# A change to a kernel

A Trainium2 kernel in raw Bass. Each change is traced through the code before it is run; then its result is given, and at the end why.

## The inputs

From the reference program:

~~~python
kernel_name = 'mk_gnn_preln_d4_gnn_r32_f04e7c'
~~~

The reference program's inputs, by name, type and shape:

~~~text
x: float32 [3125, 256]
src: int32 [50000]
dst: int32 [50000]
edge_attr_64: float32 [50000, 64]
edge_type_8: int32 [50000]
edge_weight: float32 [50000]
L0_gnn_weight: float32 [8, 256, 256]
L0_gnn_h_bias: float32 [256]
L0_gnn_loop_weight: float32 [256, 256]
L1_gnn_W1_self: float32 [256, 512]
L1_gnn_W1_neigh: float32 [256, 512]
L1_gnn_b1: float32 [512]
L1_gnn_W2_pool: float32 [512, 512]
L1_gnn_b2_pool: float32 [512]
L1_gnn_W2_self: float32 [512, 512]
L1_gnn_W2_neigh: float32 [512, 512]
L1_gnn_b2: float32 [512]
L1_gnn_W3_neigh: float32 [512, 512]
L1_gnn_b3: float32 [512]
L1_gnn_W4_self: float32 [512, 512]
L1_gnn_W4_neigh: float32 [512, 512]
L1_gnn_b4: float32 [512]
L1_gnn_W_fc: float32 [512, 256]
L1_gnn_b_fc: float32 [256]
L2_gnn_weight: float32 [256, 256]
L3_gnn_weight: float32 [320, 256]
L3_gnn_bias: float32 [256]
~~~

## The kernel

This version passes the check below. Parts that the changes do not touch are left out, as marked.

~~~python
from contextlib import ExitStack
import numpy as np
import concourse.bass as bass
from concourse import mybir
F32 = mybir.dt.float32
BF16 = mybir.dt.bfloat16
I32 = mybir.dt.int32
ALU = mybir.AluOpType
ACT = mybir.ActivationFunctionType
P = 128
UN = 5
def build_gnn(nc, x_in, src_in, dst_in, attr_in, type_in, weight_in,
# ... lines 13 to 20 left out
    T = 5 * (-(-N // (P * 5)))
# ... lines 22 to 29 left out
    GB = 8
    ROUNDS = 2 * GB * (-(-(E // P + T) // (2 * GB)))
    RI = ROUNDS // (2 * GB)
# ... lines 33 to 35 left out
    RC = ROUNDS + CAP
# ... lines 37 to 53 left out
    GROUPS = [range(p, min(p + 4, T - 5)) for p in range(0, T - 5, 4)] + [range(T - 5, T - 2), range(T - 2, T)]
# ... lines 55 to 60 left out
    with ExitStack() as ctx:
# ... lines 62 to 157 left out
        ps_m = ctx.enter_context(nc.psum_tensor("ps_m", [P, HID], F32))
# ... lines 159 to 222 left out
        def rest(i):
# ... lines 224 to 246 left out
        def ready_at(q):
            return 16 * (q + 1) + 8 if q < T - 1 else ROUNDS
# ... lines 249 to 266 left out
        def group_of(p):
            return next(j for j, g in enumerate(GROUPS) if p in g)
# ... lines 269 to 271 left out
        SUMS5 = (len(GROUPS) - 2) * T
        assert GROUPS[-2] == range(T - 5, T - 2) and GROUPS[-1] == range(T - 2, T)
# ... lines 274 to 294 left out
        ds = sems("ds", "bias part1 rest part2 part3 used mm out rows sent")
        block_in = [sem(f"block_in{b}") for b in range(NB)]
        ranked = [sem(f"ranked{b}") for b in range(NB)]
        L = {"t0": sems("t0", f"{made} out kept sent0 sent1"), "tm": sems("tm", "kept"),
             "thp": sems("thp", f"{made} out"), "tv": sems("tv", "turned lhs mm part1 rest part2 part3 sums made"),
             "t2": sems("t2", "turned lhs mm out"),
             "ro": sems("ro", "rows turned lhs mm part1 rest part2 part3 sums made out")}
# ... lines 302 to 314 left out
        PER_PASS = GB + ROUNDS
# ... lines 316 to 414 left out
        def _(sp):
# ... lines 416 to 522 left out
            for j, group in enumerate(GROUPS[:-2]):
# ... lines 524 to 720 left out
        def _(act):
# ... lines 722 to 858 left out
            def second(k):
                act.wait_ge(ds["rest"], k + 1)
                act.activation(part(1, 1, some_of(k)), rest(k), ACT.Copy).then_inc(ds["part2"], 1)
# ... lines 862 to 891 left out
                act.activation(tile_in[:, t % 2, 0:D], acc256[:, t, :], ACT.Identity, scale=rdeg[:, t:t + 1])\
                    .then_inc(S["in"], 1)
            def pool_turned(t):
                act.wait_ge(S["turned"], t + 1)
                act.activation(H[:, t, :], ps_T[t % 2][:, :], ACT.Copy).then_inc(S["lhs"], 1)
            def pool_out(t):
                act.wait_ge(S["mm"], t + 1)
                act.activation(acc512[:, POOL_AT[t], :], ps_o[t % 4][:, :], ACT.Relu).then_inc(S["out"], 1)
            pool_in(0)
            pool_in(1)
            pool_turned(0)
            for t in range(T):
                if t + 1 < T:
                    pool_turned(t + 1)
                if t + 2 < T:
                    pool_in(t + 2)
                pool_out(t)
            S = L["tv"]
            def second3(q):
                act.wait_ge(S["rest"], q + 1)
                act.activation(set_part(q, 1), set_rest(q), ACT.Copy).then_inc(S["part2"], 1)
            act.wait_ge(kept, 16)
            act.wait_ge(ea["sum"], T)
            def own(q):
                act.wait_ge(L["thp"]["mm"], T + q - DIRECT + 1)
                act.activation(H[:, tile_at(q), :], ps_o[q % 5][:, :], ACT.Copy).then_inc(L["thp"]["out"], 1)
            for q in range(T):
                for ahead in AHEAD[q] if q < DIRECT else ():
                    own(ahead)
                t = tile_at(q)
                w(act, S["mm"], q - 1)
                act.wait_ge(S["turned"], q + 1)
                act.activation(tile_T[:, q % 2, :], ps_m[:, :], ACT.Copy).then_inc(S["lhs"], 1)
                if q >= SET_RING:
                    act.wait_ge(S["sums"], (set_of(q - SET_RING) + 1) * T)
                act.wait_ge(S["mm"], q + 1)
                act.activation(acc512[:, t, :], ps_T[q % 2][:, :], ACT.Copy)
                act.activation(set_part(q, 0), ps_T[q % 2][:, :], ACT.Copy).then_inc(S["part1"], 1)
                second3(q)
            def second4(t):
                act.wait_ge(ds["rest"], TI + t + 1)
                act.activation(part(4, 1, t), rest4(t), ACT.Copy).then_inc(ds["part2"], 1)
            for t in range(T):
                act.wait_ge(ds["rows"], t + 1)
                act.activation(part(4, 0, t), H[:, t, D:2 * D], ACT.Copy).then_inc(ds["part1"], 1)
                if t:
                    second4(t - 1)
            second4(T - 1)
            act.wait_ge(pr["norm"], 1)
            act.activation(normtmp[:, :, :], normtmp[:, :, :], ACT.Sqrt).then_inc(pr["norm"], 1)
            S = L["t2"]
            def row2(t):
                act.wait_ge(ln_ready, LN + TI + t)
                act.activation(H[:, t, 0:D], x[:, t, :], ACT.Relu, bias=nmr[:, t:t + 1], scale=rstd[:, t:t + 1]).then_inc(S["out"], 1)
            for t in range(T):
                act.wait_ge(ln_var, LN + TI + t)
                act.activation(std[:, t:t + 1], std[:, t:t + 1], ACT.Sqrt).then_inc(ln_std, 1)
                if t not in (0, HALF_T):
                    row2(t - 1)
                if t in (HALF_T - 1, T - 1):
                    row2(t)
            S = L["tv"]
            for c in range(-(-T // 4)):
                n = min(4, T - 4 * c)
                w(act, S["mm"], T + 4 * (c - 1))
                act.wait_ge(S["turned"], T + c + 1)
                act.activation(tile_T[0:DE, c % 2, 0:n * P], ps_T[c % 2][0:DE, 0:n * P], ACT.Copy).then_inc(S["lhs"], 1)
            S = L["ro"]
            def second6(q):
                act.wait_ge(S["rest"], q + 1)
                act.activation(last_part(q, 1), last_rest(q), ACT.Copy).then_inc(S["part2"], 1)
            def root6(q):
                t = tile_at(q)
                act.wait_ge(ln_var, LN + TI + T + q)
                act.activation(std[:, t:t + 1], std[:, t:t + 1], ACT.Sqrt).then_inc(ln_std, 1)
            def summed_turned(q):
                act.wait_ge(L["t2"]["turned"], q + 1)
                act.activation(tile_T[:, q % 2, D:2 * D], ps_m[:, 0:D], ACT.Copy).then_inc(L["t2"]["lhs"], 1)
            def rows6(q):
                t = tile_at(q)
# ... lines 972 to 978 stand in the diff
                if q >= RING:
                    act.wait_ge(S["sums"], (group_of(q - RING) + 1) * T)
                act.wait_ge(S["mm"], q + 1)
                act.activation(H[:, t, 0:D], ps_m[:, D:2 * D], ACT.Copy)
                act.activation(last_part(q, 0), ps_m[:, D:2 * D], ACT.Copy).then_inc(S["part1"], 1)
# ... lines 984 to 991 stand in the diff
                    summed_turned(q + 1)
            second6(T - 1)
        @block.tensor
        def _(pe):
            pe.wait_ge(pr["const"], 8)
            def turn(S, T_, s, widths, n_in=1):
                pe.wait_ge(S["in"], (T_ + 1) * n_in)
                for k, width in enumerate(widths):
                    mm = pe.transpose(ps_T[s][0:width, k * P:(k + 1) * P], tile_in[:, s, k * P:k * P + width], ident[:, :])
                mm.then_inc(S["turned"], 1)
            def count(step, s, first):
                pe.wait_ge(pr["hot"], HOT0 + step * 2 + 2)
                for c in range(HC):
                    mm = pe.matmul(ps_m[0:T, 0:P], hi_hot[:, s, c, :], lo_hot[:, s, c, :],
                                   start=first and c == 0, stop=c == HC - 1, skip_group_check=True)
                mm.then_inc(pr["hist"], 1)
            S = L["t0"]
            def turn0(t, s, ago=2):
                w(pe, S["lhs"], t + 1 - ago)
                turn(S, t, s, [P] * KD)
            def multiply0(t, s, beside={}):
                if isinstance(t, int) and t == 0:
                    pe.wait_ge(ld["loopw"], 1)
                pe.wait_ge(S["lhs"], t + 1)
                for c in range(4):
                    w(pe, S["out"], (t - 1) * 4 + c + 1)
                    for k in range(KD):
                        mm = pe.matmul(ps_o[c][:, :], tile_T[:, s, k * P:(k + 1) * P], w0[:, k, c * HID:(c + 1) * HID],
                                       start=k == 0, stop=k == KD - 1)
                    mm.then_inc(S["mm"], 1)
                    if c in beside:
                        beside[c]()
                w(pe, S["kept"], t)
                for k in range(KD):
                    pe.matmul(ps_o[4][:, 0:D], tile_T[:, s, k * P:(k + 1) * P], loopw[:, k, :], start=k == 0, stop=False)
                pe.matmul(ps_o[4][:, 0:D], ident[:, :], x[:, t, :], start=False, stop=True).then_inc(S["mm"], 1)
            def carry():
                pe.wait_ge(pr["sums"], 1)
                pe.matmul(ps_m[0:T, 0:2], upper, tot, start=True, stop=True).then_inc(pr["carry"], 1)
            def columns():
                pe.wait_ge(pr["key"], 1)
                for a, row in enumerate((0, 3, 4)):
                    mm = pe.transpose(ps_m[:, P + a * 32:P + a * 32 + T], hist[:, row, :], ident[0:T, 0:T])
                mm.then_inc(pr["turned"], 1)
            def first_tiles(t):
                turn0(t, 0, 1)
                count(t * 2, 0, isinstance(t, int) and t == 0)
                beside = {1: lambda: count(t * 2 + 1, 1, False)}
                if isinstance(t, int) and t == UN - 1:
                    beside.update({2: carry, 3: columns})
                multiply0(t, 0, beside)
            loop(pe, UN, first_tiles, tail=1)
            turn0(UN, 1)
            def pair(k):
                for u in range(2):
                    t = k * 2 + u + UN
                    if not (isinstance(k, int) and k == (T - UN) // 2 - 1 and u):
                        turn0(t + 1, u)
                    multiply0(t, 1 - u)
            loop(pe, (T - UN) // 2, pair, tail=1)
            pe.wait_ge(S["out"], 4 * T)
            pe.wait_ge(S["kept"], T)
            done = 0
            for i in range(TURNS):
                for j in steps_of(i):
                    t, half, window = STEPS[j]
                    b = j % 2
                    pe.wait_ge(ab["hot"], 2 * j + 2)
                    for g in range(4):
                        bank = 4 * half + g if t == 0 else done
                        w(pe, ab["copied"], bank - 6)
                        done += t != 0 or window != 0
                        for n in range(4):
                            mm = pe.matmul(banks[bank % 7][:, 0:16 * T].rearrange("p (h c) -> p h c", c=16)[:, :, 4 * n:4 * n + 4],
                                           lo_one[b][:, :, 4 * g + n],
                                           hi_one[b].rearrange("p (h q) n -> p h q n", q=4)[:, :, :, 4 * g + n],
                                           start=n == 0 and (t != 0 or window == 0), stop=t != 0 or window != 0,
                                           skip_group_check=True)
                        mm.then_inc(ab["mm"], 1)
            pe.wait_ge(ab["copied"], 8 * T)
# ... lines 1072 to 1152 left out
            def pooled_and_y(q):
# ... lines 1154 to 1161 left out
                w(pe, S["rest"], q - 1)
# ... lines 1163 to 1176 left out
                    if a not in some:
                        continue
                    m, n = PIECES_BEFORE[j] + c, len(SETS[j])
                    pe.wait_ge(ranked[m % 2], 16 * (OWN[m % 2] + m // 2 + 1))
                    for t in range(a, z):
                        w(pe, S["made"], j * T + t - 4)
                        for b in reversed(range(n)):
                            for k in range(3):
                                mm = pe.matmul(sum_bank(j, t)[:, :], piece_of(m, n, z - a)[:, b, (t - a) * P:(t - a + 1) * P],
                                               set_part(SETS[j][n - 1 - b], k), start=b == n - 1 and k == 0, stop=b == 0 and k == 2)
                        mm.then_inc(S["sums"], 1)
            def dense(n):
                d = PASS[n]
                for hb, (a, z) in enumerate(HALVES):
                    for s in range(T):
                        k = d * BLOCKS + hb * T + s
                        if hb == 0 and (n == 4 or s % UN == 0):
                            pe.wait_ge(ds["part3"], TI + s + 1 if n == 4 else s // UN + 1)
                        pe.wait_ge((block_in if k < BLOCKS else ranked)[k % NB], 16 * (k // NB + 1 + (LATER[k % NB] if k >= BLOCKS else 0)))
                        of = tile_at(s) if n == 1 else s
                        for t in range(a, z):
                            if s == 0 and hb and (t - a) % 2 == 0:
                                pe.wait_ge(ds["out"], d * T + min(t - a + 2, HALVES[0][1]))
                            for m in range(3):
                                mm = pe.matmul(dense_out(t), adj_in[k % NB][:, (t - a) * P:(t - a + 1) * P], part(n, m, of),
                                               start=s == 0 and m == 0 and (t - a) % 2 == 0, stop=s == T - 1 and m == 2,
                                               skip_group_check=True)
                            if s == T - 1:
                                mm.then_inc(ds["mm"], 1)
                        if s < T - 1:
                            mm.then_inc(ds["used"], 1)
                pe.wait_ge(ds["out"], (d + 1) * T)
            pe.wait_ge(fo["out"], out_n)
            dense(1)
            pool()
            for q in range(T):
                for ahead in AHEAD[q] if q < DIRECT else ():
                    own_ahead(ahead)
                pooled_and_y(q)
                set_sums(q // 3 - 1, sums_of(q))
            set_sums(len(SETS) - 1, range(T))
            pe.wait_ge(L["tv"]["made"], len(SETS) * T)
            pe.wait_ge(ld["l3"], 64)
            dense(4)
            S = L["tv"]
            pe.wait_ge(pr["norm_in"], 1)
            def turn_attributes(c):
                pe.wait_ge(S["lhs"], T + max(c - 1, 0))
                for t in range(4 * c, min(4 * c + 4, T)):
                    mm = pe.transpose(ps_T[c % 2][0:DE, t % 4 * P:(t % 4 + 1) * P], attr_sum[:, t, :], ident[:, :])
                mm.then_inc(S["turned"], 1)
            turn_attributes(0)
            for c in range(-(-T // 4)):
                if 4 * (c + 1) < T:
                    turn_attributes(c + 1)
                pe.wait_ge(S["lhs"], T + c + 1)
                for t in range(4 * c, min(4 * c + 4, T)):
                    if t % 2 == 0:
                        pe.wait_ge(S["made"], len(SETS) * T + max(t - 6, 0))
                    pe.matmul(ps_o[t // 2 % 4][:, t % 2 * D:(t % 2 + 1) * D], tile_T[0:DE, c % 2, t % 4 * P:(t % 4 + 1) * P],
                              wl3[0:DE, KD, :], start=t % 2 == 0, stop=True, skip_group_check=True).then_inc(S["mm"], 1)
            pe.wait_ge(S["made"], (len(SETS) + 1) * T)
            S = L["ro"]
            uses = [len(range(b, len(PASS) * BLOCKS, NB)) + LATER[b] for b in range(NB)]
            def group(j, hb):
                a, z = HALVES[hb]
                pe.wait_ge(S["part3"], GROUPS[j][-1] + 1)
                for b in range(len(GROUPS[j])):
                    uses[b] += 1
                    pe.wait_ge(ranked[b], 16 * uses[b])
                for t in range(a, z):
                    if (t - a) % 2 == 0:
                        w(pe, S["made"], j * T + min(t - a + 2, HALF_T) if hb else (j - 1) * T + min(HALF_T + t + 2, T))
                    for b, q in enumerate(GROUPS[j]):
                        for m in range(3):
                            mm = pe.matmul(dense_out(t), last_block[b][:, (t - a) * P:(t - a + 1) * P], last_part(q, m),
                                           start=b == 0 and m == 0 and (t - a) % 2 == 0, stop=b == len(GROUPS[j]) - 1 and m == 2,
                                           skip_group_check=True)
                    mm.then_inc(S["sums"], 1)
            def summed(q):
                t, S2 = tile_at(q), L["t2"]
                pe.wait_ge(acc_done, first_round(5) + ready_at(q))
                w(pe, S["part1"], q)
                for k in range(KD):
                    mm = pe.transpose(ps_m[:, k * P:(k + 1) * P], acc256[:, t, k * P:(k + 1) * P], ident[:, :])
                mm.then_inc(S2["turned"], 1)
                pe.wait_ge(S2["lhs"], q + 1)
                for k in range(KD):
                    mm = pe.matmul(ps_m[:, 0:D], tile_T[:, q % 2, D + k * P:D + (k + 1) * P], wl2[:, k, :],
                                   start=k == 0, stop=k == KD - 1)
                mm.then_inc(S2["mm"], 1)
            def multiplied(q):
                t = tile_at(q)
                pe.wait_ge(S["rows"], q + 1)
                w(pe, S["rest"], q)
                for k in range(KD):
                    mm = pe.transpose(ps_m[:, k * P:(k + 1) * P], H[:, t, k * P:(k + 1) * P], ident[:, :])
                mm.then_inc(S["turned"], 1)
                pe.wait_ge(S["lhs"], q + 1)
                for k in range(KD):
                    mm = pe.matmul(ps_m[:, D:2 * D], tile_T[:, q % 2, k * P:(k + 1) * P], wl3[:, k, :], start=k == 0, stop=k == KD - 1)
                mm.then_inc(S["mm"], 1)
            summed(0)
            for q in range(T):
                multiplied(q)
# ... lines 1282 to 1288 stand in the diff
                if q == T - 2:
                    summed(T - 1)
            def end(hb, made, sources):
                a, z = HALVES[hb]
                for t in range(a, z):
                    if (t - a) % 2 == 0:
                        pe.wait_ge(S["made"], made + min(t - a + 2, HALF_T))
                    for b, (q, block) in enumerate(sources):
                        for m in range(3):
                            mm = pe.matmul(dense_out(t), block[:, (t - a) * P:(t - a + 1) * P], last_part(q, m),
                                           start=b == 0 and m == 0 and (t - a) % 2 == 0, stop=b == len(sources) - 1 and m == 2,
                                           skip_group_check=True)
                    mm.then_inc(S["sums"], 1)
            pe.wait_ge(S["part3"], T)
            pe.wait_ge(ranked[3], 16 * (uses[3] + 1))
            pe.wait_ge(kept, 48)
            end(0, SUMS5, [(T - 2, last_block[3]), (T - 1, last_block[NB])])
            for b in range(3):
                pe.wait_ge(ranked[b], 16 * (uses[b] + 1))
            pe.wait_ge(ranked[3], 16 * (uses[3] + 2))
            pe.wait_ge(kept, 64)
            end(1, SUMS5 + HALF_T, [(T - 5 + b, end_block[b]) for b in range(3)] + [(T - 2, last_block[0]), (T - 1, last_block[1])])
        @block.vector
        def _(ve):
            ch = Chain(ve, dve_chain)
            marks = (mark[:, k:k + 1] for k in range(MARKS))
            bc = lambda a, n: a.unsqueeze(2).to_broadcast([a.shape[0], a.shape[1], n])
            ve.wait_ge(pr["const"], 8)
            ch(ve.tensor_copy(iota_b, iota_i[:, :]))
            ve.wait_ge(ld["edges"], 16)
            ch(ve.tensor_scalar(edge_i[:, 4, :], edge_i[:, 0, :], P - 1, None, ALU.bitwise_and))
            ch(ve.tensor_scalar(edge_i[:, 5, :], edge_i[:, 0, :], 7, None, ALU.logical_shift_right))
            ch.sync()
            ch.link(ve.tensor_copy(edge_b, edge_i[:, 4:6, :]))
            def layer_norm(c):
                a, z = FIRST_LN[c]
                for t in range(a, z):
                    ch(ve.bn_stats(stats[:, t, :], x[:, t, :]))
                ch.sync()
                for t in range(a, z):
                    ch(ve.bn_aggr(mv[:, t, :], stats[:, t, :]))
                ch.sync()
                ve.tensor_scalar(std[:, a:z], mv[:, a:z, 1], EPS, None, ALU.add).then_inc(ln_var, 1)
                ve.wait_ge(ln_std, c + 1)
                ch.link(ve.reciprocal(rstd[:, a:z], std[:, a:z]))
                ve.scalar_tensor_tensor(out=nmr[:, a:z], in0=mv[:, a:z, 0], scalar=-1.0, in1=rstd[:, a:z],
                                        op0=ALU.mult, op1=ALU.mult).then_inc(ln_ready, 1)
            def hot(step, s):
                at = bass.ds(step * HC, HC)
                ve.tensor_tensor(lo_hot[:, s, :, :], bc(edge_b[:, 0, at], P),
                                 iota_b[0:EP, :].unsqueeze(1).to_broadcast([EP, HC, P]), ALU.is_equal)\
                    .then_inc(pr["hot"], 1)
                ve.tensor_tensor(hi_hot[:, s, :, :], bc(edge_b[:, 1, at], T),
                                 iota_b[0:EP, 0:T].unsqueeze(1).to_broadcast([EP, HC, T]), ALU.is_equal)\
                    .then_inc(pr["hot"], 1)
            def hot_dst(i):
                for s in range(2):
                    w(ve, pr["hist"], i * 2 + s - 1)
                    hot(i * 2 + s, s)
            hot(0, 0)
            ve.wait_ge(ld["x"], 16)
            layer_norm(0)
            hot(1, 1)
            ve.wait_ge(ld["w0"], 16 * (R + 2))
            ve.tensor_scalar(loopw, loopw, HALF, None, ALU.mult).then_inc(ld["loopw"], 1)
            loop(ve, HS // 2, hot_dst, first=1)
            ve.wait_ge(ld["x2"], 32)
            layer_norm(1)
            ve.wait_ge(ld["order"], 48)
            e3 = edge3.rearrange("p (c r) -> p c r", r=3)
            e3i = edge3.bitcast(I32).rearrange("p (c r) -> p c r", r=3)
            ve.tensor_copy(e3i[:, :, 0], edge_i[:, 1, :]).then_inc(pr["hot"], 1)
            ve.scalar_tensor_tensor(out=e3i[:, :, 1], in0=edge_i[:, 1, :], scalar=float(R), in1=edge_i[:, 2, :],
                                    op0=ALU.mult, op1=ALU.add).then_inc(pr["hot"], 1)
            ve.tensor_copy(e3[:, :, 2], edge_i[:, 3, :].bitcast(F32)).then_inc(pr["hot"], 1)
            ch(ve.tensor_copy(iota_f[:, :], iota_i[:, :]))
            ch(ve.tensor_copy(part_f[:, :], part_i[:, :]))
            ch.sync()
            ve.wait_ge(pr["hist"], HS)
            ch.link(ve.tensor_copy(hist[:, 0, :], ps_m[0:T, 0:P]))
# ... lines 1369 to 1418 left out
            ch(ve.tensor_scalar(small_i[:, 0, 0:T], small[:, 3, :], float(ROUNDS), None, ALU.min))
            ch.link(ve.tensor_scalar(caps[:, :], small[:, 3, :], -1.0, float(ROUNDS), ALU.mult, ALU.add))
# ... lines 1421 to 1432 left out
            ch.link(ve.tensor_scalar(ends[:, :], small[0:1, 7, :], float(ROUNDS), 1.0, ALU.min, ALU.max))
            ch.link(ve.memset(ends[:, 0:1], ROUNDS))
            ch.link(ve.memset(slots_w[:, T, :], ZROW))
            def flatten(i):
# ... lines 1437 to 1450 left out
                _, offs = nc.values_load_multi_w_load_instructions(
                    small_i[0:1, 0, i * UN:(i + 1) * UN], engines=[ve.engine], min_val=0, max_val=ROUNDS,
# ... lines 1453 to 1580 left out
            def first_rest1(k):
                ve.wait_ge(ds["part1"], k + 1)
                w(ve, ds["part3"], k - 1)
                ve.tensor_tensor(rest(k), H[:, some_of(k), 0:D], part(1, 0, some_of(k)), ALU.subtract).then_inc(ds["rest"], 1)
            def third1(k):
                ve.wait_ge(ds["part2"], k + 1)
                ve.tensor_tensor(part(1, 2, some_of(k)), rest(k), part(1, 1, some_of(k)), ALU.subtract).then_inc(ds["part3"], 1)
# ... lines 1588 to 1751 left out
            def own_row(q):
# ... lines 1753 to 1755 left out
                add_to(tile_at(q), bank, S3["rest"], q + 1)
                ve.tensor_tensor(set_rest(q), bank[:, :], set_part(q, 0), ALU.subtract).then_inc(S3["rest"], 1)
# ... lines 1758 to 1779 left out
            for m in range(sums_by(ROUNDS - 1), (len(SETS) - 1) * T):
# ... lines 1781 to 1789 left out
            def split4(t):
# ... lines 1791 to 1793 left out
                ve.tensor_tensor(rest4(t), H[:, t, D:2 * D], part(4, 0, t), ALU.subtract).then_inc(ds["rest"], 1)
# ... lines 1795 to 1802 left out
                    split4(t - 1)
                if t >= 2:
                    third4(t - 2)
            ve.wait_ge(kept, 32)
            ch.link(ve.tensor_tensor(x[:, :, :], x[:, :, :], biasA[:, 0:D].unsqueeze(1).to_broadcast([P, T, D]), ALU.add))
            for t in range(T):
                ch(ve.scalar_tensor_tensor(out=x[:, t, :], in0=H[:, t, 0:D], scalar=rdeg1[:, t:t + 1], in1=x[:, t, :],
                                           op0=ALU.mult, op1=ALU.add))
            ch.sync()
            spilled_rows(4, D, "averaged", x)
            def reciprocal2(t):
                ve.wait_ge(ln_std, LN + TI + t)
                ch.link(ve.reciprocal(rstd[:, t:t + 1], std[:, t:t + 1]))
                ve.scalar_tensor_tensor(out=nmr[:, t:t + 1], in0=mv[:, t, 0:1], scalar=-1.0, in1=rstd[:, t:t + 1],
                                        op0=ALU.mult, op1=ALU.mult).then_inc(ln_ready, 1)
            def tile2(t):
                ve.wait_ge(ds["out"], PASS[4] * T + t + 1)
                ch.link(ve.bn_stats(stats[:, t, :], x[:, t, :]))
                ch.link(ve.bn_aggr(mv[:, t, :], stats[:, t, :]))
                ve.tensor_scalar(std[:, t:t + 1], mv[:, t, 1:2], EPS, None, ALU.add).then_inc(ln_var, 1)
                if t not in (0, HALF_T):
                    reciprocal2(t - 1)
                if t in (HALF_T - 1, T - 1):
                    reciprocal2(t)
            ve.tensor_scalar(normtmp[:, 1, :], outdeg[:, :], 1.0, None, ALU.max).then_inc(pr["norm"], 1)
            collect(4, tile2)
            ve.wait_ge(pr["norm"], 2)
            ch(ve.reciprocal(norm_out[:, :], normtmp[:, 1, :]))
            ch.link(ve.reciprocal(norm_in[:, :], normtmp[:, 0, :]))
            ve.memset(next(marks), 0.0).then_inc(pr["norm_in"], 1)
            ve.wait_ge(ld["l3"], 64)
            S6 = L["ro"]
            def attribute_rows(tiles):
                S = L["tv"]
                for t in tiles:
                    ve.wait_ge(S["mm"], T + min(t // 2 * 2 + 2, T))
                    ve.scalar_tensor_tensor(out=H[:, t, D:2 * D], in0=ps_o[t // 2 % 4][:, t % 2 * D:(t % 2 + 1) * D],
                                            scalar=norm_in[:, t:t + 1], in1=biasC[:, 0:D], op0=ALU.mult, op1=ALU.add)\
                        .then_inc(S["made"], 1)
            def moments(q):
                t = tile_at(q)
                ve.wait_ge(L["t2"]["mm"], q + 1)
                ch.link(ve.scalar_tensor_tensor(out=x[:, t, :], in0=ps_m[:, 0:D], scalar=0.0, in1=x[:, t, :],
                                                op0=ALU.max, op1=ALU.add))
                ch.link(ve.bn_stats(stats[:, t, :], x[:, t, :]))
                ch.link(ve.bn_aggr(mv[:, t, :], stats[:, t, :]))
                ve.tensor_scalar(std[:, t:t + 1], mv[:, t, 1:2], EPS, None, ALU.add).then_inc(ln_var, 1)
            def scales(q):
                t = tile_at(q)
                ve.wait_ge(ln_std, LN + TI + T + q)
                ch.link(ve.reciprocal(rstd[:, t:t + 1], std[:, t:t + 1]))
                ch.link(ve.tensor_tensor(rstd[:, t:t + 1], rstd[:, t:t + 1], norm_out[:, t:t + 1], ALU.mult))
                ve.scalar_tensor_tensor(out=nmr[:, t:t + 1], in0=mv[:, t, 0:1], scalar=-1.0, in1=rstd[:, t:t + 1],
                                        op0=ALU.mult, op1=ALU.mult).then_inc(ln_ready, 1)
            def first_rest(q):
                ve.wait_ge(S6["part1"], q + 1)
                w(ve, S6["part3"], q - 3)
                ve.tensor_tensor(last_rest(q), ps_m[:, D:2 * D], last_part(q, 0), ALU.subtract).then_inc(S6["rest"], 1)
            def third_part(q):
                ve.wait_ge(S6["part2"], q + 1)
                ve.tensor_tensor(last_part(q, 2), last_rest(q), last_part(q, 1), ALU.subtract).then_inc(S6["part3"], 1)
            def group_sums(j, hb, each=None, before=None):
                a, z = HALVES[hb]
                if before is None:
                    before = j * T + a
                w(ve, S6["made"], before)
                for t in range(a, z):
                    ve.wait_ge(S6["sums"], before + min((t - a) // 2 * 2 + 2, z - a))
                    ve.scalar_tensor_tensor(out=H[:, t, D:2 * D], in0=dense_out(t), scalar=norm_in[:, t:t + 1],
                                            in1=H[:, t, D:2 * D], op0=ALU.mult, op1=ALU.add).then_inc(S6["made"], 1)
                    if each and t > a:
                        each(t - 1)
                if each:
                    each(z - 1)
            def beside_gather(i, h):
                if (i, h) == (0, 1):
                    attribute_rows(range(0, 16))
                if (i, h) == (1, 0):
                    attribute_rows(range(16, T))
                if h:
# ... lines 1883 to 1889 stand in the diff
                for j, group in enumerate(GROUPS):
                    late = j == len(GROUPS) - 3
                    if (i, h) == ((group[-1] + 4, 1) if late else (group[-1] + 5, 0)):
                        group_sums(j, 0)
# ... lines 1894 to 1908 stand in the diff
                ve.scalar_tensor_tensor(out=acc256[:, t, :], in0=H[:, t, D:2 * D], scalar=0.0, in1=x[:, t, :],
# ... lines 1910 to 1917 stand in the diff
            group_sums(len(GROUPS) - 2, 0, last_parts)
            ve.wait_ge(S6["made"], SUMS5 + HALF_T)
            spilled_rows(6, D, "scaled", H[:, :, D:2 * D])
            group_sums(len(GROUPS) - 1, 0, last_tile, SUMS5 + HALF_T)
            group_sums(len(GROUPS) - 1, 1, last_tile, SUMS5 + 2 * HALF_T)
_INS = ['x', 'src', 'dst', 'edge_attr_64', 'edge_type_8', 'edge_weight',
        'L0_gnn_weight', 'L0_gnn_h_bias', 'L0_gnn_loop_weight',
        'L1_gnn_W1_self', 'L1_gnn_W1_neigh', 'L1_gnn_b1', 'L1_gnn_W2_pool', 'L1_gnn_b2_pool',
        'L1_gnn_W2_self', 'L1_gnn_W2_neigh', 'L1_gnn_b2', 'L1_gnn_W3_neigh', 'L1_gnn_b3',
        'L1_gnn_W4_self', 'L1_gnn_W4_neigh', 'L1_gnn_b4', 'L1_gnn_W_fc', 'L1_gnn_b_fc',
        'L2_gnn_weight', 'L3_gnn_weight', 'L3_gnn_bias']
def kernel(**inputs):
    import concourse.bacc as _bacc
    from concourse import mybir as _mybir
    from concourse.bass_utils import run_bass_kernel_spmd as _run
    nc = _bacc.Bacc("TRN2", target_bir_lowering=False, num_devices=1)
    arrays, args = {}, []
    for name in _INS:
        a = np.ascontiguousarray(inputs[name])
        arrays[f"in_{name}_dram"] = a
        args.append(nc.dram_tensor(f"in_{name}_dram", a.shape, _mybir.dt.from_np(a.dtype), kind="ExternalInput").ap())
    args.append(nc.dram_tensor("out_0_dram", arrays["in_x_dram"].shape, F32, kind="ExternalOutput").ap())
    build_gnn(nc, *args)
    r = _run(nc, [arrays], core_ids=[0])
    return r.results[0]["out_0_dram"]
~~~

## The check

Each version is built for the chip and then run in the instruction-level simulator with its race detector on. The run must end, and the outputs must be finite and agree with the reference within bounds. A version can fail by a data race, a semaphore race, a deadlock, NaN or inf, wrong values, a read of memory that it has not written, or a refusal by the build. The simulator fills memory that was never written with NaN and refuses most reads of bytes that still belong to an earlier tile.

## Change 1, to the kernel above

~~~diff
--- before.py
+++ after.py
@@ -972,7 +972,7 @@
                 act.wait_ge(ln_ready, LN + TI + T + q)
                 act.activation(H[:, t, 0:D], x[:, t, :], ACT.Relu, bias=nmr[:, t:t + 1], scale=rstd[:, t:t + 1])\
                     .then_inc(S["rows"], 1)
-                if 0 < q < T - 1:
+                if 0 < q < T - 2:
                     second6(q - 1)
                 act.wait_ge(S["turned"], q + 1)
                 act.activation(tile_T[:, q % 2, 0:D], ps_m[:, 0:D], ACT.Copy).then_inc(S["lhs"], 1)
@@ -984,8 +984,9 @@
             summed_turned(0)
             for q in range(T):
                 if q == T - 1:
+                    summed_turned(q)
+                if q >= T - 2:
                     second6(q - 1)
-                    summed_turned(q)
                 root6(q)
                 rows6(q)
                 if q + 1 < T - 1:
@@ -1282,7 +1283,7 @@
                 if q + 1 < T - 1:
                     summed(q + 1)
                 for j, g in enumerate(GROUPS[:-1]):
-                    if q == g[-1] + 1:
+                    if q == g[-1] + (1 if j < len(GROUPS) - 2 else 0):
                         group(j, 0)
                     if q == g[-1] + (3 if j < len(GROUPS) - 3 else 2) and j < len(GROUPS) - 2:
                         group(j, 1)
@@ -1883,7 +1884,7 @@
                     if 0 <= i - 3 < T - 3:
                         third_part(i - 3)
                 else:
-                    if 0 <= i - 2:
+                    if 0 <= i - 2 < T - 2:
                         scales(i - 2)
                     if 0 <= i - 3:
                         first_rest(i - 3)
@@ -1894,15 +1895,14 @@
                     if (i, h) == ((group[-1] + 6, 0) if late else (group[-1] + 6, 1)) and j < len(GROUPS) - 2:
                         group_sums(j, 1)
             def moments_at(r):
-                for q in range(T - 1):
+                for q in range(T - 2):
                     if r == ready_at(q) + 4:
                         moments(q)
                 if r == ROUNDS - 12:
                     third_part(T - 3)
+                    moments(T - 2)
                 if r == ROUNDS - 8:
-                    first_rest(T - 2)
-                if r == ROUNDS - 4:
-                    third_part(T - 2)
+                    scales(T - 2)
             rounds(5, D, "weighted", turns=RI, hook=beside_gather, each_round=moments_at)
             def last_tile(t):
                 ve.wait_ge(S6["made"], SUMS5 + HALF_T + t + 1)
@@ -1910,8 +1910,11 @@
                                         op0=ALU.max, op1=ALU.add).then_inc(S6["out"], 1)
             def last_parts(t):
                 if t == 5:
+                    first_rest(T - 2)
                     moments(T - 1)
                     scales(T - 1)
+                if t == 7:
+                    third_part(T - 2)
                 if t == HALF_T - 1:
                     first_rest(T - 1)
                     third_part(T - 1)
~~~

### Trace

**Step 1. Hunks.**
- ACT `rows6`: the inner `second6(q - 1)` now runs for 0 < q < T-2. It touches `rest`, `part2`, `last_part(.,1)`.
- ACT `ro` loop: at q = T-1 `summed_turned(T-1)` now precedes `second6(T-2)`. At q = T-2 `second6(T-3)` stands before `root6`.
- PE: `group(len-2, 0)` moves from q = T-2 to q = T-3. It touches the `dense_out` banks, `ranked[0..2]`, `uses`, `sums`.
- DVE hook: `scales(T-2)` is dropped at i = T.
- DVE `moments_at`: `moments(T-2)` goes to ROUNDS-12 and `scales(T-2)` to ROUNDS-8. `first_rest(T-2)` and `third_part(T-2)` leave.
- DVE `last_parts`: `first_rest(T-2)` runs at t = 5 and `third_part(T-2)` at t = 7.

**Step 2. Is each call still made exactly once, in order?**
`second6`: inside `rows6`, q = 1..T-3 gives 0..T-4. The loop at q = T-2 gives T-3, at q = T-1 gives T-2, and the tail gives T-1.

`moments`: the old trigger for T-2 was `ready_at(T-2) + 4` = 16(T-1)+12 = 16T-4. The old code ran `first_rest(i - 3)` unguarded in the hook and `first_rest(T-2)` at ROUNDS-8, so the last i is T, RI = T+1 and ROUNDS = 16T+16. The old place was therefore ROUNDS-20, and the new one is ROUNDS-12. The range `T - 2` excludes a second call.

`scales`: the hook at i = 2..T-1 gives 0..T-3, then T-2 at ROUNDS-8 and T-1 in `last_parts`.

`third_part`: the hook gives 0..T-4, then T-3 at ROUNDS-12, T-2 at t = 7, T-1 at HALF_T-1. The old `third_part(T - 3)` at ROUNDS-12 already needed `first_rest(T-3)` from hook (T,0), so that hook precedes ROUNDS-12 on the in-order DVE queue. No count is lost or doubled.

**Step 3. First trips.** At q = 0, ACT does `summed_turned(0)`, `root6(0)`, `rows6(0)`, `summed_turned(1)`. At q = 1, `rows6(1)` still runs `second6(0)` after its row. A middle trip is also unchanged on all three engines.

**Step 4. Does PE's earlier group form a cycle?**
PE at q = T-3: `multiplied(T-3)`, `summed(T-2)`, `group(len-2,0)`. The group waits for `part3` >= T-2, whose last increment is `third_part(T-3)` at ROUNDS-12. That waits for `part2` >= T-2, which is `second6(T-3)`.

On ACT this now follows `rows6(T-3)` and `summed_turned(T-2)`. The latter needs `turned` from `summed(T-2)`, which PE issues before the group. It waits for `acc_done` at ready 16T-8 = ROUNDS-24, already passed by DVE's rounds, and for `part1` >= T-2 from `rows6(T-3)`. `second6(T-3)` then needs `rest` >= T-2, that is `first_rest(T-3)` in hook (T,0). Every link points backwards.

Had `second6(T-3)` stayed in `rows6(T-2)`, it would stand behind `ln_ready` of `scales(T-2)`, which DVE now issues after `third_part(T-3)`. That would have been a cycle; the line `if q >= T - 2: second6(q - 1)`, ahead of `root6`, removes it.

**Step 5. The group's other waits.** `made` for j = len-2, hb = 0 reaches (len-3)T + min(HALF_T+t+2, T), at most (len-2)T = SUMS5. Those increments are `group_sums(len-3, 1)`. For the late group, group[-1] = T-6, so it runs at (T,0), before ROUNDS-12. It needs `sums` from PE's `group(len-3,1)` at q = T-6+2 = T-4, already issued.

`uses`: `group(len-3,0)` is at T-5 and `group(len-3,1)` at T-4, with earlier groups before them. The call order is the same, so each `ranked` target is the same number. The SP lines that issue the loads are left out; nothing printed ties them to `multiplied(T-2)`.

**Step 6. Are the `dense_out` banks free earlier?** The `made` wait covers DVE's reads of the previous half. The group's own sums are read by `group_sums(len-2, 0, last_parts)`, which waits for SUMS5 + pairs. The next `sums` come from `end`. `sums` therefore rises in the same sequence. ACT's `(group_of(q - RING) + 1) * T` waits see the count no later than before.

**Step 7. Tile T-2.** DVE at ROUNDS-12, after `third_part(T-3)`: `moments(T-2)` waits for `t2 mm` >= T-1, from `summed(T-2)`, ahead of the group. It increments `ln_var`. ACT `root6(T-2)` then increments `ln_std`, having only `second6(T-3)` in front. At ROUNDS-8 `scales(T-2)` runs, then `rows6(T-2)`. PE's `multiplied(T-2)` waits for `rows` >= T-1 before overwriting `ps_m[:, 0:D]`; rows follow scales, which follow moments, so the moments read is finished.

**Step 8. Tile T-1 and the late `first_rest(T-2)`.**
PE: `multiplied(T-2)`, then `summed(T-1)` at q == T-2, after `acc_done` at ROUNDS and `part1` >= T-1. It needs `t2 lhs` >= T. ACT now does `summed_turned(T-1)` directly after `rows6(T-2)`, with no `rest` wait between. DVE at t = 5 does `first_rest(T-2)` (`part1` >= T-1), then `moments(T-1)` (`t2 mm` >= T), then `scales(T-1)`. The last needs `root6(T-1)`, behind `second6(T-2)`, whose `rest` >= T-1 was just given. This closes.

`third_part(T-2)` at t = 7 needs that `part2`. `attribute_rows(range(16, T))` implies T above 16, hence T >= 20. With `HALVES` split near the middle, HALF_T-1 lies beyond 7. Even at 7 the `if` order would keep T-2 first.

**Step 9. Does PE's write race with `first_rest(T-2)` on `ps_m`?** It reads `ps_m[:, D:2*D]`; `summed(T-1)` writes `ps_m[:, 0:D]` after only `part1`. Bytes are disjoint, and `first_mm` clears bits, not data, as the Trainium skill's PSUM page says. The bank is shared, however, and that page says a TensorE write against a VectorE read of one bank and quadrant collides.

The old placement ordered this pair through `acc_done` at ROUNDS. For a middle q, `summed(q+1)` is ready at 16(q+2)+8 while `first_rest(q)` runs at hook i = q+3, round 16(q+3). That pair is equally unordered in the version given as passing, with the same columns, so the check evidently does not reject this form. `multiplied(T-1)`, which overwrites D:2D, has `w(pe, S["rest"], q)` = T-1, closing the byte hazard.

**Step 10. Rings.** `first_rest(T-2)` asks for `part3` >= T-5 and has T-2. `first_rest(T-1)` asks for T-4 and has T-1. PE reads `last_part(T-2, m)` only in `end`, after `part3` >= T. `tile_T[:, (T-1)%2, D:2D]` was last read by `summed(T-3)`, long before `turned` T. SP's uses of these counters are left out.

**Step 11. Forecast.** No cycle or missing wait appears. The riskiest new access is the late `first_rest(T-2)` read beside `summed(T-1)`; its bytes are held by `w(pe, S["rest"], q)` in `multiplied`. The tightest wait is PE's group on `part3`, freed by the hoisted `second6(T-3)`. The version should pass. The residual doubt is the shared bank of `ps_m` and the unseen SP loads.

Verdict before the run: it passes the check (chance of passing: 82 in 100).

### Result

The version failed with a data race.

~~~text
PsumBankConflict: PSUM bank conflict (core 0): DVE READ(ps_m) and the earlier PE WRITE(ps_m) both use PSUM bank 7, partitions 0-31, and nothing orders them: the earlier instruction is PE instruction #9723 and engine DVE is only synchronized with PE instructions through #9721.
Prior Instruction I-20559 :  PE Matmult out=[dt.float32@ps_m_set+128:[[512, 128], [1, 128]]] in=[dt.float32@ident_set:[[128, 128], [1, 128]], dt.float32@acc_set+384:[[12800, 128], [1, 128]]] start_tensor_calc=True stop_tensor_calc=True is_transpose=True tile_size=(128, 128) tile_position=(0, 0)  update:S[t2_turned]++1
Current Instruction I-40501 : DVE TensorTensor wait:S[ro_part3]>=19 out=[dt.float32@acc_set+10112:[[12800, 128], [1, 256]]] in=[dt.float32@ps_m_set+256:[[512, 128], [1, 256]], dt.bfloat16@acc_set+17408:[[25600, 128], [1, 256]]] op=AluOpType.subtract  update:S[ro_rest]++1
~~~

## Trying a fix

The wait `ro_part3` >= 19 is `q - 3` for `first_rest(22)`. Row length 12800 fits T = 25, so this is `first_rest(T-3)` in hook (T,0). Offset 384 is tile 1, likely `summed(T-2)`, the second transpose. Before the change, `moments(T-2)` stood at 16T-4, ahead of that hook; its `t2 mm` wait finished `summed(T-2)` before the bank was read. Moving it to ROUNDS-12 removed that order. Step 9 is wrong that middle pairs are unordered: `moments(q+1)` precedes `first_rest(q)`. The same slip stands in `last_parts`, where `first_rest(T-2)` precedes `moments(T-1)`; its former order came from `acc_done`. Each read needs the following `summed` finished first. Restoring one trigger and swapping two calls supplies it, keeping the earlier group and the later scales.

~~~diff
--- before.py
+++ after.py
@@ -1896,10 +1896,9 @@
                         group_sums(j, 1)
             def moments_at(r):
-                for q in range(T - 2):
+                for q in range(T - 1):
                     if r == ready_at(q) + 4:
                         moments(q)
                 if r == ROUNDS - 12:
                     third_part(T - 3)
-                    moments(T - 2)
                 if r == ROUNDS - 8:
                     scales(T - 2)
@@ -1911,6 +1910,6 @@
             def last_parts(t):
                 if t == 5:
+                    moments(T - 1)
                     first_rest(T - 2)
-                    moments(T - 1)
                     scales(T - 1)
                 if t == 7:
~~~

Both `first_rest` reads now follow a `t2 mm` wait that covers the next `summed`, and the next PE write to `ps_m` waits for `rows` and `rest`. No cycle forms: `summed_turned(T-1)` stands before `second6(T-2)`, so `moments(T-1)` can finish before `first_rest(T-2)`, and `scales(T-1)` comes after both. The remaining risk is a hidden fault around the earlier group and the left-out SP loads, which likely follow the same counters. Chance of passing: 84 in 100.

The patched version passed the check.

The run confirms that the patched version passes the check; it was not run on a chip. The patch cures the fault by ordering the reads after the matmuls. It gives up the later place of `moments(T-2)`, and `first_rest(T-2)` now waits for `summed(T-1)`. The earlier group and the later `scales(T-2)` stay. No run tested the swap in `last_parts` alone, so its need rests on the code. That the write is `summed(T-2)` does not need the left-out `tile_at`: the transpose updates `t2_turned`, `part1` orders everything up to `multiplied(T-3)` before the read, and `multiplied(T-2)` waits for a row that follows `scales(T-2)`, which DVE issues later. That ROUNDS-20 comes before hook (T,0) rests on the left-out body of `rounds`; the message and the passing run agree with it. The try's sentence that each read needs the following `summed` finished first is too strict: a read that is finished before that `summed` starts is also safe, as `first_rest(T-2)` was before the change through `acc_done`.

## Why change 1 failed

The deciding rule, in the check's message and in the Trainium skill's "PSUM — Partial Sum Buffer", is that two engines may not touch one bank and quadrant at once, even in disjoint columns. What protected the read before the change was the `ve.wait_ge(L["t2"]["mm"], q + 1)` in `moments(T-2)`, passed ahead of the hook. By that page an overlap on a chip raises `PSUM_COLLISION` and mostly gives the reader wrong data (not run).

The trace in hindsight. Step 9 is where it failed. It called the middle pair "equally unordered in the version given as passing" and concluded that the check "evidently does not reject this form". That was assumed from round numbers, without looking for a wait that DVE had already passed.

Step 2 had the numbers, ROUNDS-20 moved to ROUNDS-12, but never set the hook at ROUNDS-16 between them. Step 4 placed `summed(T-2)` and `first_rest(T-3)` side by side and tested only for a cycle.

Step 9 did see a true second gap, `first_rest(T-2)` at t = 5 beside `summed(T-1)`. It cited the right bank rule, then dismissed it. The patched version orders this pair too, through the `t2 mm` wait of `moments(T-1)`. Step 11's statement that no missing wait appears was therefore false twice.

To carry over. When a call that waits on another engine is moved later on its queue, list every access between its old and new place and check whether that wait was what ordered it. When an access itself is moved later, check also whether another engine's access was held back by a signal that the moved one used to precede. For PSUM accesses of two engines, check by bank and quadrant, not by bytes.
